# Gated-block kernel: the GpSimd stage that adds the residual in the feed-forward pipeline is rescheduled relative to the other stages

A Trainium2 kernel in raw Bass, reviewed for correctness before it was run.

## The reference

~~~python
import numpy as np
import jax
import jax.numpy as jnp
def _softmax(x, axis=-1):
    return jax.nn.softmax(x, axis=axis)
def _gelu(x):
    return jax.nn.gelu(x, approximate=True)
def _silu(x):
    return jax.nn.silu(x)
def _sigmoid(x):
    return jax.nn.sigmoid(x)
def _layernorm(x, axis=-1, eps=1e-05):
    m = jnp.mean(x, axis=axis, keepdims=True)
    v = jnp.var(x, axis=axis, keepdims=True)
    return (x - m) / jnp.sqrt(v + eps)
def _scatter_add(tgt, idx, src, axis=0):
    return tgt.at[idx].add(src)
def _segment_sum(src, seg, n):
    return jax.ops.segment_sum(src, seg, n)
kernel_name = 'mk_flamingo_gated_d1_seqx_r4_5f485a'
def setup_inputs(seed: int=0):
    np.random.seed(seed)
    _w = jnp.asarray
    def _rec_inputs():
        import jax
        import jax.numpy as jnp
        _rk = jax.random.key(seed)
        x = -0.0003929 + 0.9999 * jax.random.normal(jax.random.fold_in(_rk, 1), (4, 512, 1024), jnp.float32)
        _lenS = 512 - jax.random.randint(jax.random.fold_in(_rk, 7), (4,), 0, max(1, 512 // 4) + 1, jnp.int32)
        _lenS2 = 64 - jax.random.randint(jax.random.fold_in(_rk, 8), (4,), 0, max(1, 64 // 4) + 1, jnp.int32)
        _ctx_4096P = jax.random.normal(jax.random.fold_in(_rk, 11), (4, 16, 1024), jnp.float32)
        _ctx_4096c = jax.random.dirichlet(jax.random.fold_in(_rk, 511), 0.3 * jnp.ones((16,), jnp.float32), (4, 64))
        _ctx_4096t = jnp.einsum('bsk,bkd->bsd', _ctx_4096c, _ctx_4096P)
        _ctx_4096t = _ctx_4096t * jax.lax.rsqrt(jnp.mean(jnp.square(_ctx_4096t)) + 1e-12) * 0.953939
        ctx_4096 = 2.81802e-05 + 1.00001 * (_ctx_4096t + 0.3 * jax.random.normal(jax.random.fold_in(_rk, 611), (4, 64, 1024), jnp.float32))
        _g = jax.random.normal(jax.random.fold_in(_rk, 9001), (2, 1), jnp.float32)
        _g = jnp.sign(_g) * jnp.maximum(jnp.abs(_g), 1.0) + (_g == 0) * 1.0
        g_xattn = _g[0]
        g_ffn = _g[1]
        return (x, ctx_4096, g_xattn, g_ffn)
    x, ctx_4096, g_xattn, g_ffn = _rec_inputs()
    def _L0_xattn_setup():
        import jax, jax.numpy as jnp
        import numpy as np
        EMB_DIM = 1024
        NHEADS = 32
        KVHEADS = 8
        HEAD_DIM = 128
        ROPE_BASE = 10000.0
        def _rope(x):
            B, H, S, D = x.shape
            inv_freq = 1.0 / ROPE_BASE ** (jnp.arange(0, D, 2, dtype=jnp.float32) / D)
            ang = jnp.arange(S, dtype=jnp.float32)[:, None] * inv_freq[None, :]
            cos = jnp.concatenate([jnp.cos(ang), jnp.cos(ang)], axis=-1)
            sin = jnp.concatenate([jnp.sin(ang), jnp.sin(ang)], axis=-1)
            x1, x2 = (x[..., :D // 2], x[..., D // 2:])
            rot = jnp.concatenate([-x2, x1], axis=-1)
            return x * cos + rot * sin
        key = jax.random.key(seed)
        ks = jax.random.split(key, 7)
        B, S = (2, 512)
        std_qk = EMB_DIM ** (-0.5)
        std_vd = (1.0 / (EMB_DIM * NHEADS * HEAD_DIM) ** 0.5) ** 0.5
        return {'q': jax.random.normal(ks[0], (B, S, EMB_DIM), jnp.float32), 'k': jax.random.normal(ks[1], (B, S, EMB_DIM), jnp.float32), 'v': jax.random.normal(ks[2], (B, S, EMB_DIM), jnp.float32), 'Wq': jax.random.normal(ks[3], (NHEADS * HEAD_DIM, EMB_DIM), jnp.float32) * std_qk, 'Wk': jax.random.normal(ks[4], (KVHEADS * HEAD_DIM, EMB_DIM), jnp.float32) * std_qk, 'Wv': jax.random.normal(ks[5], (KVHEADS * HEAD_DIM, EMB_DIM), jnp.float32) * std_vd, 'Wd': jax.random.normal(ks[6], (EMB_DIM, NHEADS * HEAD_DIM), jnp.float32) * std_vd}
    _L0_xattn_all = _L0_xattn_setup()
    _L0_xattn_in = {k: v for k, v in _L0_xattn_all.items() if k in ('Wq', 'Wk', 'Wv', 'Wd')}
    del _L0_xattn_all
    def _L0_ffn_setup():
        import jax, jax.numpy as jnp
        import numpy as np
        H = 1024
        I = 512
        SWIGLU_LIMIT = 10.0
        QMAX = 127.0
        def _quantize_weight(w):
            s = jnp.maximum(jnp.max(jnp.abs(w), axis=1) / QMAX, 1e-08)
            q = jnp.clip(jnp.round(w / s[:, None]), -QMAX, QMAX)
            return (q.astype(jnp.float32), s.astype(jnp.float32))
        def _dynamic_quant(x, inv_smooth):
            xs = x.astype(jnp.float32) * inv_smooth
            scale = jnp.maximum(jnp.max(jnp.abs(xs), axis=-1, keepdims=True) / QMAX, 1e-08)
            q = jnp.clip(jnp.round(xs / scale), -QMAX, QMAX)
            return (q, scale)
        def _quant_gemm(q, x_scale, w_q, w_scale):
            acc = q @ w_q.T
            return acc * x_scale * w_scale[None, :]
        key = jax.random.key(seed)
        ks = jax.random.split(key, 4)
        x = jax.random.normal(ks[0], (2, 1024, H), dtype=jnp.float32)
        w_gate, s_wgate = _quantize_weight(jax.random.normal(ks[1], (I, H)) * 0.02)
        w_up, s_wup = _quantize_weight(jax.random.normal(ks[2], (I, H)) * 0.02)
        w_down, s_wdown = _quantize_weight(jax.random.normal(ks[3], (H, I)) * 0.02)
        inv_gate = jnp.ones((H,), jnp.float32)
        inv_up = jnp.ones((H,), jnp.float32)
        inv_inter = jnp.ones((I,), jnp.float32)
        return {'x': x, 'w_gate': w_gate, 's_wgate': s_wgate, 'w_up': w_up, 's_wup': s_wup, 'w_down': w_down, 's_wdown': s_wdown, 'inv_gate': inv_gate, 'inv_up': inv_up, 'inv_inter': inv_inter}
    _L0_ffn_all = _L0_ffn_setup()
    _L0_ffn_in = {k: v for k, v in _L0_ffn_all.items() if k in ('w_gate', 's_wgate', 'w_up', 's_wup', 'w_down', 's_wdown', 'inv_gate', 'inv_up', 'inv_inter')}
    del _L0_ffn_all
    return {'x': x, 'ctx_4096': ctx_4096, 'g_xattn': g_xattn, 'g_ffn': g_ffn, 'L0_xattn_Wq': _L0_xattn_in['Wq'], 'L0_xattn_Wk': _L0_xattn_in['Wk'], 'L0_xattn_Wv': _L0_xattn_in['Wv'], 'L0_xattn_Wd': _L0_xattn_in['Wd'], 'L0_ffn_w_gate': _L0_ffn_in['w_gate'], 'L0_ffn_s_wgate': _L0_ffn_in['s_wgate'], 'L0_ffn_w_up': _L0_ffn_in['w_up'], 'L0_ffn_s_wup': _L0_ffn_in['s_wup'], 'L0_ffn_w_down': _L0_ffn_in['w_down'], 'L0_ffn_s_wdown': _L0_ffn_in['s_wdown'], 'L0_ffn_inv_gate': _L0_ffn_in['inv_gate'], 'L0_ffn_inv_up': _L0_ffn_in['inv_up'], 'L0_ffn_inv_inter': _L0_ffn_in['inv_inter']}
def reference(x, ctx_4096, g_xattn, g_ffn, L0_xattn_Wq, L0_xattn_Wk, L0_xattn_Wv, L0_xattn_Wd, L0_ffn_w_gate, L0_ffn_s_wgate, L0_ffn_w_up, L0_ffn_s_wup, L0_ffn_w_down, L0_ffn_s_wdown, L0_ffn_inv_gate, L0_ffn_inv_up, L0_ffn_inv_inter):
    import jax
    import jax.numpy as jnp
    def _L0_xattn_ref(q, k, v, Wq, Wk, Wv, Wd):
        import jax, jax.numpy as jnp
        import numpy as np
        EMB_DIM = 1024
        NHEADS = 32
        KVHEADS = 8
        HEAD_DIM = 128
        ROPE_BASE = 10000.0
        def _rope(x):
            B, H, S, D = x.shape
            inv_freq = 1.0 / ROPE_BASE ** (jnp.arange(0, D, 2, dtype=jnp.float32) / D)
            ang = jnp.arange(S, dtype=jnp.float32)[:, None] * inv_freq[None, :]
            cos = jnp.concatenate([jnp.cos(ang), jnp.cos(ang)], axis=-1)
            sin = jnp.concatenate([jnp.sin(ang), jnp.sin(ang)], axis=-1)
            x1, x2 = (x[..., :D // 2], x[..., D // 2:])
            rot = jnp.concatenate([-x2, x1], axis=-1)
            return x * cos + rot * sin
        B, Sq, _ = q.shape
        Skv = k.shape[1]
        queries = (q @ Wq.T).reshape(B, Sq, NHEADS, HEAD_DIM).transpose(0, 2, 1, 3)
        keys = (k @ Wk.T).reshape(B, Skv, KVHEADS, HEAD_DIM).transpose(0, 2, 1, 3)
        values = (v @ Wv.T).reshape(B, Skv, KVHEADS, HEAD_DIM).transpose(0, 2, 1, 3)
        queries = _rope(queries)
        keys = _rope(keys)
        exp = NHEADS // KVHEADS
        keys = jnp.repeat(keys, exp, axis=1)
        values = jnp.repeat(values, exp, axis=1)
        scale = HEAD_DIM ** (-0.5)
        scores = jnp.einsum('bhqd,bhkd->bhqk', queries, keys) * scale
        causal = jnp.tril(jnp.ones((Sq, Skv), dtype=bool))
        scores = jnp.where(causal[None, None], scores, jnp.finfo(scores.dtype).min)
        attn = jax.nn.softmax(scores, axis=-1)
        ctx = jnp.einsum('bhqk,bhkd->bhqd', attn, values)
        ctx = ctx.transpose(0, 2, 1, 3).reshape(B, Sq, NHEADS * HEAD_DIM)
        return ctx @ Wd.T
    def _L0_ffn_ref(x, w_gate, s_wgate, w_up, s_wup, w_down, s_wdown, inv_gate, inv_up, inv_inter):
        import jax, jax.numpy as jnp
        import numpy as np
        H = 1024
        I = 512
        SWIGLU_LIMIT = 10.0
        QMAX = 127.0
        def _quantize_weight(w):
            s = jnp.maximum(jnp.max(jnp.abs(w), axis=1) / QMAX, 1e-08)
            q = jnp.clip(jnp.round(w / s[:, None]), -QMAX, QMAX)
            return (q.astype(jnp.float32), s.astype(jnp.float32))
        def _dynamic_quant(x, inv_smooth):
            xs = x.astype(jnp.float32) * inv_smooth
            scale = jnp.maximum(jnp.max(jnp.abs(xs), axis=-1, keepdims=True) / QMAX, 1e-08)
            q = jnp.clip(jnp.round(xs / scale), -QMAX, QMAX)
            return (q, scale)
        def _quant_gemm(q, x_scale, w_q, w_scale):
            acc = q @ w_q.T
            return acc * x_scale * w_scale[None, :]
        orig_shape = x.shape
        x_flat = x.reshape(-1, H).astype(jnp.bfloat16)
        qg, sg = _dynamic_quant(x_flat, inv_gate)
        qu, su = _dynamic_quant(x_flat, inv_up)
        gate_out = _quant_gemm(qg, sg, w_gate, s_wgate)
        up_out = _quant_gemm(qu, su, w_up, s_wup)
        inter = jax.nn.silu(gate_out) * up_out
        inter = jnp.clip(inter, -SWIGLU_LIMIT, SWIGLU_LIMIT).astype(jnp.bfloat16)
        qi, si = _dynamic_quant(inter, inv_inter)
        out = _quant_gemm(qi, si, w_down, s_wdown)
        return out.reshape(orig_shape)
    x = x + jnp.tanh(g_xattn[0]) * _L0_xattn_ref(_layernorm(x, axis=-1), ctx_4096, ctx_4096, L0_xattn_Wq, L0_xattn_Wk, L0_xattn_Wv, L0_xattn_Wd)
    x = x + jnp.tanh(g_ffn[0]) * _L0_ffn_ref(_layernorm(x, axis=-1), L0_ffn_w_gate, L0_ffn_s_wgate, L0_ffn_w_up, L0_ffn_s_wup, L0_ffn_w_down, L0_ffn_s_wdown, L0_ffn_inv_gate, L0_ffn_inv_up, L0_ffn_inv_inter)
    return x
_drawn_inputs = setup_inputs
def setup_inputs(seed=0):
    import zlib
    import numpy as np
    out = dict(_drawn_inputs(seed))
    spreads = {'L0_ffn_inv_gate': (1.0, 0.6),
     'L0_ffn_inv_up': (1.0, 0.598),
     'L0_ffn_inv_inter': (1.0, 0.6)}
    factors = {'L0_ffn_s_wgate': 4.703, 'L0_ffn_s_wup': 5.322, 'L0_ffn_s_wdown': 4.502}
    for name, (base, spread) in spreads.items():
        noise = np.random.default_rng([zlib.crc32(name.encode()), seed]).standard_normal(out[name].shape)
        drawn = base * np.exp(spread * noise) if base else spread * noise
        out[name] = jnp.asarray(drawn.astype(out[name].dtype))
    for name, factor in factors.items():
        out[name] = (out[name] * factor).astype(out[name].dtype)
    return out
~~~

## The kernel before

This version passed the check below.

Parts that the change does not touch are left out, as marked.

~~~python
from contextlib import ExitStack
import numpy as np
import concourse.bass as bass
from concourse import mybir
F32 = mybir.dt.float32
F32R = mybir.dt.float32r
BF16 = mybir.dt.bfloat16
ACT = mybir.ActivationFunctionType
ALU = mybir.AluOpType
AX_X = mybir.AxisListType.X
P = 128
BATCH, SEQ, DIM = 4, 512, 1024
HEADS, KV_HEADS, HD, KEYS = 32, 8, 128, 64
FFN = 512
HALVES = 2
EC = DIM // P
FC = FFN // P
HTOK = BATCH * SEQ // HALVES
HTILES = HTOK // P
TILES = HALVES * HTILES
PTILES = SEQ // P
HKEYS = BATCH * KEYS // HALVES
PAIRS = HEADS // 2
UPP = HTILES // 2
GROUPS = KV_HEADS
UPG = 2 * UPP
UNITS = PAIRS * UPP
CH = 512
KVC = 256
KVB = 2 * DIM // KVC
SMALL = 3 * KVB + 12
GAP = 18688 - 17408 - 1024 - 18
SCALE = float(HD) ** -0.5
EPS = 1e-5
MAGIC = 12582912.0
QMAX = 127.0
LIMIT = 10.0
MASKED = -3.0e38
C_ID, C_COS, C_SIN, C_MASK, C_KCOS, C_KSIN = 0, 128, 128 + 4 * 128, 128 + 8 * 128, 192 + 8 * 128, 320 + 8 * 128
C_ATT = C_KCOS
C_ALL = C_KSIN + 128
def constants():
# ... lines 43 to 52 left out
    t[:, C_KCOS:C_KSIN] = np.tile(cos[:KEYS], (2, 1))
    t[:, C_KSIN:] = np.tile(sin[:KEYS], (2, 1))
    return t
def gated_block(nc, x, ctx_t, g_att, g_ffn, wq_t, wk_t, wv_t, wd_t, wg_t, wu_t, wo_t,
                s_gate, s_up, s_down, inv_gate, inv_up, inv_inter, consts, out):
    kv_dram = nc.dram_tensor("kv_scratch", (HALVES * GROUPS, P, 3, HKEYS), F32, kind="Internal").ap()
    x1_dram = nc.dram_tensor("x1_scratch", (TILES, P, DIM), F32, kind="Internal").ap()
    root = ExitStack()
    with root:
        def sem(name):
            return root.enter_context(nc.semaphore(name))
        def sb(stack, name, shape, dt):
            return stack.enter_context(nc.sbuf_tensor(name, [P] + shape, dt))
# ... lines 66 to 76 left out
        psum = root.enter_context(nc.psum_tensor("psum", [P, 8 * CH], F32))
# ... lines 78 to 170 left out
        xa_in = [sem("xa_in0"), sem("xa_in1")]
        xb_in = [sem("xb_in0"), sem("xb_in1")]
        y_done, xg_done, xu_done = sem("y_done"), sem("xg_done"), sem("xu_done")
        amax_done, imax_done = sem("amax_done"), sem("imax_done")
# ... lines 175 to 180 left out
        ti_ps, qi_done, dn_ps = sem("ti_ps"), sem("qi_done"), sem("dn_ps")
        ogate_done, r_done, sum2_done = sem("ogate_done"), sem("r_done"), sem("sum2_done")
        out_store = [sem("out_store0"), sem("out_store1")]
        Q_BANK, T_BANK, S_BANK, O_BANK, V_BANK = 0, 2, 3, 4, 6
# ... lines 185 to 200 left out
        def _(sp):
# ... lines 202 to 302 left out
            def run(i, todo, there):
                for s in todo:
# ... lines 305 to 307 left out
                    if there(s - 2):
                        if there(s - 4):
                            sp.wait_ge(sum2_done, i * 2 + (s - 3))
                        sp.dma_start(xb[:, s % 2, :], x1_dram[i * 2 + (s - 2), :, :]).then_inc(xb_in[s % 2], 16)
                    if there(s - 3):
                        sp.wait_ge(sum2_done, i * 2 + (s - 2))
                        sp.dma_start(out[i * 2 + (s - 3), :, :], res[:, (s - 3) % 2, :]).then_inc(out_store[(s - 3) % 2], 16)
            run(0, range(4), lambda n: n >= 0)
            with sp.Fori(2, TILES // 2) as i:
                run(i, range(2), lambda n: True)
            run(0, range(TILES, TILES + 3), lambda n: n < TILES)
            for k in range(2):
                sp.wait_ge(xa_in[k], 16 * (TILES // 2 + 1))
                sp.wait_ge(out_store[k], 16 * (TILES // 2))
        @block.tensor
        def _(pe):
# ... lines 324 to 352 left out
            for half in range(HALVES):
# ... lines 354 to 364 left out
                def run(base, pair0, todo, there):
# ... lines 366 to 430 left out
                    for s in todo:
# ... lines 432 to 456 left out
                        if there(s - 2):
                            outputs(s - 2, 1)
                run(half * UNITS, half * PAIRS, range(UPG), lambda n: n >= 0)
                with pe.Fori(1, GROUPS) as g:
                    run(g * UPG + half * UNITS, g * 2 + half * PAIRS, range(UPG), lambda n: True)
                run(half * UNITS, half * PAIRS, range(UNITS, UNITS + 3), lambda n: n < UNITS)
            def ffn(i, todo, there):
                for s in todo:
                    k = s % 2
# ... lines 466 to 490 left out
                    if there(s):
                        pe.wait_ge(rg_done, i * 2 + (s + 1))
                        for ec in range(EC):
                            ins = pe.transpose(bank(0, 2)[:, ec * P:(ec + 1) * P], xg[:, k, ec * P:(ec + 1) * P], ident)
                        ins.then_inc(tg_ps, 1)
                    if there(s - 2):
                        pe.wait_ge(ri_done, i * 2 + (s - 1))
                        if there(s - 3):
                            pe.wait_ge(r_done, i * 2 + (s - 2))
                        for c in range(FC):
                            ins = pe.transpose(bank(6)[:, c * P:(c + 1) * P], xi[:, k, c * P:(c + 1) * P], ident)
                        ins.then_inc(ti_ps, 1)
                    if there(s):
                        pe.wait_ge(ru_done, i * 2 + (s + 1))
                        for ec in range(EC):
                            ins = pe.transpose(bank(2, 2)[:, ec * P:(ec + 1) * P], xu[:, k, ec * P:(ec + 1) * P], ident)
                        ins.then_inc(tu_ps, 1)
            ffn(0, range(4), lambda n: n >= 0)
            with pe.Fori(2, TILES // 2) as i:
                ffn(i, range(2), lambda n: True)
            ffn(0, range(TILES, TILES + 3), lambda n: n < TILES)
        @block.scalar
        def _(act):
            act.wait_ge(gate_in, 32)
            act.activation(gates[:, :], gates[:, :], ACT.Tanh).then_inc(gate_done, 1)
            act.wait_ge(ctx_in, 16)
            act.activation(ctx_hi[:, :, :], ctx[:, :, :], ACT.Copy).then_inc(ctx_hi_done, 1)
            def kv_copy(m):
                b, kt = m // 2, m % 2
                g0, cols = 2 * (b % (KVB // 2)), slice(kt * P, (kt + 1) * P)
                act.wait_ge(kv_tp, m + 1)
                act.activation(k_all[:, g0:g0 + 2, cols] if m < KVB else v_all[:, 0, g0:g0 + 2, cols],
                               bank(2 + m % 2)[:, 0:KVC].rearrange("p (g k) -> p g k", g=2), ACT.Copy).then_inc(kv_out, 1)
            def split_wq(slot, k, count):
                act.wait_ge(wq_in[k % 2], count * 16)
                act.activation(wq_hi[:, slot, k * CH:(k + 1) * CH], wq_st[:, k % 2, :], ACT.Copy).then_inc(wq_hi_done, 1)
            def split_wd(k, count):
                act.wait_ge(wd_in[k % 2], count * 16)
                act.activation(wd_hi[:, k, :], wd_st[:, k % 2, :], ACT.Copy).then_inc(wd_hi_done, 1)
            for b in range(KVB):
                act.wait_ge(kv_in[b % 2], 16 * (b // 2 + 1))
                if b >= 2:
                    act.wait_ge(kv_ps, 2 * (b - 1))
                act.activation(kv_hi[:, b % 2, :, :], kv_w[:, b % 2, :, :], ACT.Copy).then_inc(kv_hi_done, 1)
                if b >= 2:
                    kv_copy(2 * (b - 2))
                    kv_copy(2 * (b - 2) + 1)
            for m in range(2 * KVB - 4, 2 * KVB):
                kv_copy(m)
            for k in range(4):
                split_wq(0, k, k // 2 + 1)
                split_wd(k, k // 2 + 1)
            act.wait_ge(eps_set, 1)
            def root(n):
                act.wait_ge(stat_done, TILES * n)
                act.activation(newton[:, 0, :], mv[:, :, 1], ACT.Sqrt, bias=eps[:, 0:1]).then_inc(root_done, 1)
            root(1)
            act.wait_ge(kv_store, 16 * 6)
            for half in range(HALVES):
                for t in range(HTILES):
                    act.wait_ge(xt_ps, half * HTILES + t + 1)
                    act.activation(xt_hi[:, :, t * P:(t + 1) * P],
                                   bank(6 * (t % 2), 2).rearrange("p (c n) -> p c n", c=EC), ACT.Copy).then_inc(xt_hi_done, 1)
                def run(base, pair0, todo, there):
                    def copy_values(s, hd):
                        par, n = (s // UPP) % 2, s % UPP
                        if n == 0 and hd == 0 and there(s - UPG):
                            act.wait_ge(o_ps, (base + (s - UPP)) * 4)
                        act.wait_ge(vw_ps, (pair0 + s // UPP) * 4 + (2 * n + hd + 1))
                        cols = slice(n * CH, (n + 1) * CH)
                        for bl in range(2):
                            rows = slice(64 * ((hd + bl) % 2), 64 * ((hd + bl) % 2) + 64)
                            act.activation(vw_hi[rows, par, bl, cols], bank(V_BANK + hd)[rows, :], ACT.Copy).then_inc(vw_hi_done, 1)
                    for s in todo:
                        par, dt = (s // UPP) % 2, s % UPP
                        nxt = pair0 + (s // UPP + 1)
                        if there(s) and dt < 2:
                            copy_values(s, 0)
                        if there(s):
                            if dt == 0 and there(s - UPP):
                                act.wait_ge(q_done, base + s)
                            split_wq(1 - par, dt, nxt * 2 + (dt // 2 + 1))
                        if there(s) and dt >= 2:
                            for k in (2 * dt - 4, 2 * dt - 3):
                                act.wait_ge(vw_ps, (pair0 + s // UPP) * 4 + (k + 1))
                                split_wd(k, nxt * 2 + (k // 2 + 1))
                        if there(s - 2):
                            act.wait_ge(pt_ps, base + (s - 1))
                            act.activation(pt_hi[:, s % 2, :, :], p_turned.rearrange("p (t n) -> p t n", t=2), ACT.Copy).then_inc(pt_hi_done, 1)
                        if there(s - 1):
                            act.wait_ge(qt_ps, base + s)
                            act.activation(q_t[:, :, :], bank(T_BANK).rearrange("p (j n) -> p j n", j=4), ACT.Copy).then_inc(qt_done, 1)
                        if there(s - 1):
                            act.wait_ge(sub_done, base + s)
                            act.activation(prob[:, :, :], prob[:, :, :], ACT.Exp, scale=SCALE).then_inc(exp_done, 1)
                        if there(s) and dt < 2:
                            copy_values(s, 1)
                run(half * UNITS, half * PAIRS, range(UPG), lambda n: n >= 0)
                with act.Fori(1, GROUPS) as g:
                    run(g * UPG + half * UNITS, g * 2 + half * PAIRS, range(UPG), lambda n: True)
                run(half * UNITS, half * PAIRS, range(UNITS, UNITS + 3), lambda n: n < UNITS)
                act.wait_ge(o_done, (half + 1) * UNITS * 4)
                for t in range(HTILES):
                    act.dma_start(x1_dram[half * HTILES + t, :, :], acc[:, t, :]).then_inc(x1_store, 16)
            root(2)
            act.wait_ge(fw_in[0], 16)
            act.activation(wg[:, :, :].rearrange("p c n -> p (c n)"), w_st[:, 0, :], ACT.Copy).then_inc(fw_done, 1)
            act.wait_ge(small_done, SMALL)
            def rows(n, k, at):
                act.wait_ge(xa_in[k], at * 16)
                act.activation(yb[:, k, :], xa[:, k, :], ACT.Identity, scale=rstd2[:, bass.ds(n, 1)],
                               bias=shift2[:, bass.ds(n, 1)]).then_inc(y_done, 1)
            def ffn(i, todo, there):
                for s in todo:
                    k = s % 2
                    if there(s - 1):
                        act.wait_ge(tg_ps, i * 2 + s)
                        act.activation(qg[:, 1 - k, :, :].rearrange("p c n -> p (c n)"), bank(0, 2), ACT.Copy, bias=-MAGIC).then_inc(qg_done, 1)
                    if there(s - 3):
                        act.wait_ge(ti_ps, i * 2 + (s - 2))
                        act.activation(qi[:, (s - 3) % 2, :, :].rearrange("p c n -> p (c n)"), bank(6), ACT.Copy, bias=-MAGIC).then_inc(qi_done, 1)
                    if there(s - 1):
                        act.wait_ge(tu_ps, i * 2 + s)
                        act.activation(qu[:, 1 - k, :, :].rearrange("p c n -> p (c n)"), bank(2, 2), ACT.Copy, bias=-MAGIC).then_inc(qu_done, 1)
                    if there(s + 1):
                        if there(s - 1):
                            act.wait_ge(xu_done, i * 2 + s)
                            act.wait_ge(xg_done, i * 2 + s)
                        rows(i * 2 + (s + 1), 1 - k, i + (s + 1) // 2 + 1)
                    if there(s):
                        act.wait_ge(inv_done, i * 2 + (s + 1))
                        act.activation(xg[:, k, :], xg[:, k, :], ACT.Copy, scale=sc[:, k, 4:5], bias=MAGIC).then_inc(rg_done, 1)
                        act.activation(xu[:, k, :], xu[:, k, :], ACT.Copy, scale=sc[:, k, 5:6], bias=MAGIC).then_inc(ru_done, 1)
                    if there(s - 1):
                        act.wait_ge(go_done, i * 2 + s)
                        act.activation(sl[:, 1 - k, :], go[:, 1 - k, :], ACT.Silu).then_inc(sl_done, 1)
                    if there(s - 2):
                        act.wait_ge(iinv_done, i * 2 + (s - 1))
                        act.activation(xi[:, k, :], xi[:, k, :], ACT.Copy, scale=sc[:, k, 7:8], bias=MAGIC).then_inc(ri_done, 1)
                    if there(s) and s == 1 and not there(-1):
                        act.wait_ge(fw_in[2], 16)
                        act.activation(wo[:, :, :].rearrange("p c n -> p (c n)"), w_st[:, 2, :], ACT.Copy).then_inc(wo_done, 1)
            rows(0, 0, 1)
            ffn(0, range(4), lambda n: n >= 0)
            with act.Fori(2, TILES // 2 - 1) as i:
                ffn(i, range(2), lambda n: True)
            ffn(0, range(TILES - 2, TILES + 3), lambda n: n < TILES)
        @block.gpsimd
        def _(pool):
            def lower(dst, full, hi, done):
                pool.tensor_tensor(dst, full, hi.bitcast(F32), ALU.subtract).then_inc(done, 1)
            pool.wait_ge(ctx_hi_done, 1)
            lower(ctx_lo[:, :, :], ctx[:, :, :], ctx_hi[:, :, :], ctx_lo_done)
            def split_wq(slot, k, done):
                pool.wait_ge(wq_hi_done, done)
                cols = slice(k * CH, (k + 1) * CH)
                lower(wq_lo[:, slot, cols], wq_st[:, k % 2, :], wq_hi[:, slot, cols], wq_lo_done)
            def split_wd(k, done):
                pool.wait_ge(wd_hi_done, done)
                lower(wd_lo[:, k, :], wd_st[:, k % 2, :], wd_hi[:, k, :], wd_lo_done)
            for k in range(4):
                split_wq(0, k, k + 1)
                split_wd(k, k + 1)
            for half in range(HALVES):
                def run(base, pair0, todo, there):
                    for s in todo:
                        par, dt = (s // UPP) % 2, s % UPP
                        if there(s - 1):
                            pool.wait_ge(rope_mul, base + s)
                            pool.tensor_tensor(rot[:, 0, :], rot[:, 0, :], rot[:, 1, :], ALU.add).then_inc(rope_done, 1)
                        if there(s):
                            split_wq(1 - par, dt, (pair0 + (s // UPP + 1)) * 4 + (dt + 1))
                        if there(s) and dt >= 2:
                            for k in (2 * dt - 4, 2 * dt - 3):
                                split_wd(k, (pair0 + (s // UPP + 1)) * 4 + (k + 1))
                run(half * UNITS, half * PAIRS, range(UPG), lambda n: n >= 0)
                with pool.Fori(1, GROUPS) as g:
                    run(g * UPG + half * UNITS, g * 2 + half * PAIRS, range(UPG), lambda n: True)
                run(half * UNITS, half * PAIRS, range(UNITS, UNITS + 3), lambda n: n < UNITS)
            pool.wait_ge(fv_in, 16 * 6)
            def ffn(i, todo, there):
                for s in todo:
                    k = s % 2
                    if there(s - 2):
                        pool.wait_ge(uo_done, i * 2 + (s - 1))
                        pool.wait_ge(sl_done, i * 2 + (s - 1))
                        pool.tensor_tensor(go[:, k, :], sl[:, k, :], uo[:, k, :], ALU.mult).then_inc(it_done, 1)
                    if there(s):
                        if there(s - 2):
                            pool.wait_ge(tu_ps, i * 2 + (s - 1))
                        pool.wait_ge(y_done, i * 2 + (s + 1))
                        pool.tensor_tensor(xu[:, k, :], yb[:, k, :], v_iu[:, :], ALU.mult).then_inc(xu_done, 1)
                    if there(s - 2):
                        pool.wait_ge(ib_done, i * 2 + (s - 1))
                        pool.tensor_tensor(xi[:, k, :], ib[:, k, :], v_ii[:, :], ALU.mult).then_inc(xi_done, 1)
                    if there(s - 3):
                        h = (s - 3) % 2
                        pool.wait_ge(r_done, i * 2 + (s - 2))
                        pool.wait_ge(xb_in[h], (i + (s - 3) // 2) * 16 + 16)
                        pool.tensor_tensor(res[:, h, :], res[:, h, :], xb[:, h, :], ALU.add).then_inc(sum2_done, 1)
            ffn(0, range(4), lambda n: n >= 0)
            with pool.Fori(2, TILES // 2) as i:
                ffn(i, range(2), lambda n: True)
            ffn(0, range(TILES, TILES + 3), lambda n: n < TILES)
        @block.vector
        def _(dve):
            dve.memset(eps[:, 0:1], EPS).then_inc(eps_set, 1)
            def lower(dst, full, hi, done):
                dve.tensor_tensor(dst, full, hi.bitcast(F32), ALU.subtract).then_inc(done, 1)
            dve.wait_ge(kcst_in, 16)
            kcos = kcst[:, 0:HD].unsqueeze(1).broadcast_to([P, 2, HD])
            ksin = kcst[:, HD:2 * HD].unsqueeze(1).broadcast_to([P, 2, HD])
            chain = 0
            def kv_rows(m):
                nonlocal chain
                dve.wait_ge(kv_ps, m + 1)
                if m >= 1:
                    dve.wait_ge(kv_tp, m)
                if m >= KVB:
                    dve.tensor_copy(kv_a[:, :], bank(m % 2)[:, 0:KVC]).then_inc(kv_dve, 1)
                    return
                src, a, b = (v.rearrange("p (g d) -> p g d", g=2) for v in (bank(m % 2)[:, 0:KVC], kv_a[:, :], kv_b[:, :]))
                dve.tensor_tensor(a, src, kcos, ALU.mult).then_inc(small_done, 1)
                for d, e in ((slice(0, 64), slice(64, 128)), (slice(64, 128), slice(0, 64))):
                    dve.tensor_tensor(b[:, :, d], src[:, :, e], ksin[:, :, d], ALU.mult).then_inc(small_done, 1)
                chain += 3
                dve.wait_ge(small_done, chain)
                dve.tensor_tensor(kv_a[:, :], kv_a[:, :], kv_b[:, :], ALU.add).then_inc(kv_dve, 1)
            def kv_low(m):
                b, kt = m // 2, m % 2
                g0, cols = 2 * (b % (KVB // 2)), slice(kt * P, (kt + 1) * P)
                dve.wait_ge(kv_out, m + 1)
                lower(v_all[:, 1, g0:g0 + 2, cols], bank(2 + m % 2)[:, 0:KVC].rearrange("p (g k) -> p g k", g=2),
                      v_all[:, 0, g0:g0 + 2, cols], kv_out_lo)
            def statistics(parts, src):
                for n in range(2):
                    ins = dve.bn_stats(stat[:, 2 * parts + n, :], src[:, n * CH:(n + 1) * CH])
                ins.then_inc(part_done, 1)
            def aggregate(t):
                dve.bn_aggr(mv[:, t, :], stat[:, 2 * t:2 * t + 2, :]).then_inc(stat_done, 1)
            def reciprocal_root(n, done, at):
                dve.wait_ge(root_done, n)
                dve.reciprocal(newton[:, 1, :], newton[:, 0, :]).then_inc(small_done, 1)
                dve.wait_ge(small_done, at + 1)
                dve.tensor_tensor(newton[:, 2, :], newton[:, 1, :], newton[:, 1, :], ALU.mult).then_inc(small_done, 1)
                dve.wait_ge(small_done, at + 2)
                dve.scalar_tensor_tensor(out=newton[:, 2, :], in0=mv[:, :, 1], scalar=eps[:, 0:1], in1=newton[:, 2, :],
                                         op0=ALU.add, op1=ALU.mult).then_inc(small_done, 1)
                dve.wait_ge(small_done, at + 3)
                dve.tensor_scalar(newton[:, 2, :], newton[:, 2, :], -0.5, 1.5, ALU.mult, ALU.add).then_inc(small_done, 1)
                dve.wait_ge(small_done, at + 4)
                dve.tensor_tensor(done, newton[:, 1, :], newton[:, 2, :], ALU.mult).then_inc(small_done, 1)
            def row_statistics(tile):
                if tile < HTILES:
                    dve.wait_ge(x_in[tile], 16)
                    statistics(tile, acc[:, tile, :])
                else:
                    dve.wait_ge(xs_in[tile % 2], 16 * ((tile - HTILES) // 2 + 1))
                    statistics(tile, xn[:, tile % 2, :])
            for b in range(KVB + 1):
                if b < KVB:
                    dve.wait_ge(kv_hi_done, b + 1)
                    if b >= 2:
                        dve.wait_ge(kv_ps, 2 * (b - 1))
                    lower(kv_lo[:, b % 2, :, :], kv_w[:, b % 2, :, :], kv_hi[:, b % 2, :, :], kv_lo_done)
                for m in (2 * b - 2, 2 * b - 1):
                    if m >= 0:
                        kv_rows(m)
                    if m - 2 >= KVB:
                        kv_low(m - 2)
                if b >= 1:
                    row_statistics(b - 1)
                if b >= 3:
                    row_statistics(HTILES + b - 3)
            kv_low(2 * KVB - 2)
            kv_low(2 * KVB - 1)
            row_statistics(TILES - 2)
            row_statistics(TILES - 1)
            dve.wait_ge(part_done, TILES)
            for t in range(TILES):
                aggregate(t)
            dve.wait_ge(stat_done, TILES)
            dve.tensor_copy(mean1[:, :], mv[:, :, 0]).then_inc(small_done, 1)
            reciprocal_root(1, rstd1[:, :], 3 * KVB + 1)
            dve.wait_ge(small_done, 3 * KVB + 6)
            for half in range(HALVES):
                def normalise(t):
                    tile = half * HTILES + t
                    if half == 0:
                        if t >= 2:
                            dve.wait_ge(xt_ps, t - 1)
                        src = acc[:, t, :]
                    else:
                        dve.wait_ge(xl_in[t], 16)
                        src = rows_of(half, t)
                    dve.tensor_scalar(rows_of(half, t), src, mean1[:, tile:tile + 1], rstd1[:, tile:tile + 1],
                                      ALU.subtract, ALU.mult).then_inc(xn_done, 1)
                normalise(0)
                normalise(1)
                for t in range(HTILES):
                    dve.wait_ge(xt_hi_done, half * HTILES + t + 1)
                    lower(xt_lo[:, :, t * P:(t + 1) * P], bank(6 * (t % 2), 2).rearrange("p (c n) -> p c n", c=EC),
                          xt_hi[:, :, t * P:(t + 1) * P], xt_lo_done)
                    if t + 2 < HTILES:
                        normalise(t + 2)
                if half == 1:
                    for t in range(HTILES):
                        statistics(t, acc[:, t, :])
                def run(base, pair0, todo, there):
                    def rope(n):
                        pt = 2 * (n % 2)
                        src = bank(Q_BANK + n % 2).rearrange("p (t h d) -> p t h d", t=2, h=2)
                        cos = cst[:, C_COS + pt * HD:C_COS + (pt + 2) * HD].rearrange("p (t d) -> p t d", t=2)
                        sin = cst[:, C_SIN + pt * HD:C_SIN + (pt + 2) * HD].rearrange("p (t d) -> p t d", t=2)
                        dve.wait_ge(q_done, base + (n + 1))
                        if there(n - 1):
                            dve.wait_ge(qt_ps, base + n)
                        to = [rot[:, j, :].rearrange("p (t h d) -> p t h d", t=2, h=2) for j in range(2)]
                        dve.tensor_tensor(to[0], src, cos.unsqueeze(2).broadcast_to([P, 2, 2, HD]), ALU.mult)
                        for a in range(2):
                            d, e = slice(64 * a, 64 * a + 64), slice(64 - 64 * a, 128 - 64 * a)
                            ins = dve.tensor_tensor(to[1][:, :, :, d], src[:, :, :, e],
                                                    sin[:, :, d].unsqueeze(2).broadcast_to([P, 2, 2, 64]), ALU.mult)
                        ins.then_inc(rope_mul, 1)
                    def softmax_a(n):
                        dve.wait_ge(s_done, base + (n + 1))
                        if n % 2 == 0:
                            view = scores[:, 0:P].rearrange("p (h k) -> p h k", h=2)
                            dve.tensor_tensor(view, view, cst[:, C_MASK:C_MASK + KEYS].unsqueeze(1).broadcast_to([P, 2, KEYS]),
                                              ALU.add).then_inc(mask_done, 1)
                            dve.wait_ge(mask_done, pair0 * 2 + (n // 2 + 1))
                        view = scores.rearrange("p (s k) -> p s k", s=4)
                        dve.tensor_reduce(red[:, 0, :], view, AX_X, ALU.max).then_inc(max_done, 1)
                        dve.wait_ge(max_done, base + (n + 1))
                        dve.tensor_tensor(prob[:, :, :], view, red[:, 0, :].unsqueeze(2).broadcast_to([P, 4, KEYS]),
                                          ALU.subtract).then_inc(sub_done, 1)
                    def softmax_b(n):
                        dve.wait_ge(exp_done, base + (n + 1))
                        dve.tensor_reduce(red[:, 1, :], prob[:, :, :], AX_X, ALU.add).then_inc(sum_done, 1)
                        dve.wait_ge(sum_done, base + (n + 1))
                        dve.reciprocal(red[:, 2, :], red[:, 1, :]).then_inc(rcp_done, 1)
                        dve.wait_ge(rcp_done, base + (n + 1))
                        dve.scalar_tensor_tensor(out=prob[:, :, :], in0=prob[:, :, :], scalar=gates[:, 0:1],
                                                 in1=red[:, 2, :].unsqueeze(2).broadcast_to([P, 4, KEYS]),
                                                 op0=ALU.mult, op1=ALU.mult).then_inc(p_done, 1)
                    def add(n, c):
                        tile, cols = 2 * (n % UPP) + c // 2, slice((c % 2) * CH, (c % 2 + 1) * CH)
                        dve.wait_ge(o_ps, (base + n) * 4 + (c + 1))
                        src = bank(O_BANK + c % 2)
                        if n < UPP and first and c % 2 == 0:
                            dve.wait_ge(x_in[tile], 16 * (half + 1))
                        dve.tensor_tensor(acc[:, tile, cols], src, acc[:, tile, cols], ALU.add).then_inc(o_done, 1)
                    def low_values(s, hd):
                        par, n = (s // UPP) % 2, s % UPP
                        cols = slice(n * CH, (n + 1) * CH)
                        for bl in range(2):
                            rows = slice(64 * ((hd + bl) % 2), 64 * ((hd + bl) % 2) + 64)
                            dve.wait_ge(vw_hi_done, (pair0 + s // UPP) * 8 + (4 * n + 2 * hd + bl + 1))
                            lower(vw_lo[rows, par, bl, cols], bank(V_BANK + hd)[rows, :], vw_hi[rows, par, bl, cols], vw_lo_done)
                    first = not there(-1)
                    for s in todo:
                        v = there(s) and s % UPP < 2
                        if there(s - 1):
                            rope(s - 1)
                        if there(s - 2):
                            softmax_b(s - 2)
                        if there(s - 3):
                            add(s - 3, 1)
                            add(s - 3, 2)
                        if there(s - 2):
                            dve.wait_ge(pt_hi_done, base + (s - 1))
                            lower(pt_lo[:, s % 2, :, :], p_turned.rearrange("p (t n) -> p t n", t=2), pt_hi[:, s % 2, :, :], pt_lo_done)
                        if there(s - 3):
                            add(s - 3, 3)
                        if v:
                            low_values(s, 0)
                        if there(s - 1):
                            softmax_a(s - 1)
                        if there(s - 2):
                            add(s - 2, 0)
                        if v:
                            low_values(s, 1)
                run(half * UNITS, half * PAIRS, range(UPG), lambda n: n >= 0)
                with dve.Fori(1, GROUPS) as g:
                    run(g * UPG + half * UNITS, g * 2 + half * PAIRS, range(UPG), lambda n: True)
                run(half * UNITS, half * PAIRS, range(UNITS, UNITS + 3), lambda n: n < UNITS)
            dve.wait_ge(o_done, HALVES * UNITS * 4)
            for t in range(HTILES):
                statistics(HTILES + t, acc[:, t, :])
            dve.wait_ge(part_done, 2 * TILES)
            for t in range(TILES):
                aggregate(t)
            at = 3 * KVB + 6
            dve.wait_ge(stat_done, 2 * TILES)
            reciprocal_root(2, rstd2[:, :], at)
            dve.wait_ge(small_done, at + 5)
            dve.scalar_tensor_tensor(out=shift2[:, :], in0=mv[:, :, 0], scalar=-1.0, in1=rstd2[:, :],
                                     op0=ALU.mult, op1=ALU.mult).then_inc(small_done, 1)
            dve.wait_ge(fw_in[1], 16)
# ... lines 890 to 893 left out
            def clip(q, done):
                dve.tensor_scalar(q, q, QMAX, -QMAX, ALU.min, ALU.max).then_inc(done, 1)
            def ffn(i, todo, there):
                for s in todo:
                    k = s % 2
# ... lines 899 to 936 left out
                    if there(s - 3):
# ... lines 938 to 942 left out
                        dve.scalar_tensor_tensor(out=res[:, h, :], in0=bank(6, 2), scalar=gscale[:, h:h + 1], in1=v_sd[:, :],
                                                 op0=ALU.mult, op1=ALU.mult).then_inc(r_done, 1)
                    if there(s - 2):
                        dve.tensor_tensor(gscale[:, k:k + 1], sc[:, k, 6:7], gates[:, 1:2], ALU.mult).then_inc(ogate_done, 1)
                    if there(s - 1):
                        dve.wait_ge(u_ps, i * 2 + s)
                        dve.scalar_tensor_tensor(out=uo[:, 1 - k, :], in0=bank(5), scalar=sc[:, 1 - k, 3:4], in1=v_su[:, :],
                                                 op0=ALU.mult, op1=ALU.mult).then_inc(uo_done, 1)
            ffn(0, range(4), lambda n: n >= 0)
            with dve.Fori(2, TILES // 2) as i:
                ffn(i, range(2), lambda n: True)
            ffn(0, range(TILES, TILES + 3), lambda n: n < TILES)
def kernel(x, ctx_4096, g_xattn, g_ffn, L0_xattn_Wq, L0_xattn_Wk, L0_xattn_Wv, L0_xattn_Wd, L0_ffn_w_gate, L0_ffn_s_wgate,
           L0_ffn_w_up, L0_ffn_s_wup, L0_ffn_w_down, L0_ffn_s_wdown, L0_ffn_inv_gate, L0_ffn_inv_up, L0_ffn_inv_inter):
# ... lines 957 to 974 left out
    aps = [nc.dram_tensor(f"in_{n}", v.shape, mybir.dt.from_np(v.dtype), kind="ExternalInput").ap() for n, v in a.items()]
    out = nc.dram_tensor("out_x", (TILES, P, DIM), F32, kind="ExternalOutput").ap()
# ... lines 977 to 980 left out
~~~

## The change

The last GpSimd stage of the feed-forward pipeline adds the saved residual rows `xb` to the scaled down-projection `res`. It moves from three steps behind the front of the pipeline to four, so GpSimd no longer has to wait in each step for the down-projection that VectorE finishes late in that same step. The slot, the semaphore values and the drain loop are re-derived for the new lag, and the drain gets one more step.

~~~diff
--- before.py
+++ after.py
@@ -682,17 +682,17 @@
                         pool.tensor_tensor(xu[:, k, :], yb[:, k, :], v_iu[:, :], ALU.mult).then_inc(xu_done, 1)
                     if there(s - 2):
                         pool.wait_ge(ib_done, i * 2 + (s - 1))
                         pool.tensor_tensor(xi[:, k, :], ib[:, k, :], v_ii[:, :], ALU.mult).then_inc(xi_done, 1)
-                    if there(s - 3):
-                        h = (s - 3) % 2
-                        pool.wait_ge(r_done, i * 2 + (s - 2))
-                        pool.wait_ge(xb_in[h], (i + (s - 3) // 2) * 16 + 16)
+                    if there(s - 4):
+                        h = s % 2
+                        pool.wait_ge(r_done, i * 2 + (s - 3))
+                        pool.wait_ge(xb_in[h], (i + (s - 4) // 2) * 16 + 16)
                         pool.tensor_tensor(res[:, h, :], res[:, h, :], xb[:, h, :], ALU.add).then_inc(sum2_done, 1)
             ffn(0, range(4), lambda n: n >= 0)
             with pool.Fori(2, TILES // 2) as i:
                 ffn(i, range(2), lambda n: True)
-            ffn(0, range(TILES, TILES + 3), lambda n: n < TILES)
+            ffn(0, range(TILES, TILES + 4), lambda n: n < TILES)
         @block.vector
         def _(dve):
             dve.memset(eps[:, 0:1], EPS).then_inc(eps_set, 1)
             def lower(dst, full, hi, done):
~~~

## The check

The check is the build for the chip, then a run in the instruction-level simulator with its race detector on. The run must end, and the outputs must be finite and agree with the reference within bounds. The ways it can end:

A. it passes
B. a data race: two accesses to the same memory (SBUF, PSUM or DRAM) that nothing orders, a PSUM bank conflict among them
C. a semaphore race: a wait that different increments can meet, or an increment or clear that is not ordered with a wait and can change what the wait sees
D. deadlock or hang: instructions wait on each other for ever, whether the build finds the cycle, the simulator stops, or the run times out
E. NaN or inf turns up in an output or on the way
F. wrong values: finite, but they differ from the reference by more than the check allows
G. a read of memory that was never written or still holds another tile's data, or an access out of bounds
H. the build refuses the kernel: no space, an operand or instruction that the hardware rules do not allow, or a check of the builder such as low-precision accumulation
I. the chip stops the program with an error

## The review, before the run

Notation: step s is the pipeline step and tile n is numbered 0 to 15. The add for tile n used to run at GpSimd step n+3 and now runs at step n+4.

**Coverage.** The prologue `range(4)` does no add. `Fori(2, 8)` adds tiles 2i-4 and 2i-3, which is 0 to 11. The drain `range(TILES, TILES + 4)` adds 12 to 15. That makes sixteen `sum2_done` increments in tile order. At s = 19 no other GpSimd stage is active.

**Indices.** `h = s % 2` is the parity of n. `r_done` is awaited at `i * 2 + (s - 3)` = n+1. `xb_in[h]` is awaited at `(i + (s - 4) // 2) * 16 + 16` = 16(n//2+1). At i=2, s=0 the values are 1 and 16. At s=19 they are 16 and 128, and tile 15 is the eighth load of slot 1.

**xb.** SP reloads the slot with tile s-2 after `sp.wait_ge(sum2_done, i * 2 + (s - 3))`, so tile s-4 has been added. The wait names the tile and stays correct under the new lag.

**res.** SP stores tile s-3 after `sum2_done` reaches s-2. VectorE reuses a `res` slot two tiles later. Its wait lies in the omitted lines before `r_done`, and `out_store` can order it after the store. That store already follows the add.

**Ordering lost from the earlier `r_done` wait.** This is the subtle part. GpSimd overwrites `xi[:, k, :]` for tile s-2 with no direct wait on `ti_ps`, although TensorE transposed tile s-4 from that slot.
- Formerly the `r_done` wait for tile s-4, at the end of step s-1, covered it. Now GpSimd has only seen `r_done` for tile s-5 at that point.
- Step s still begins with `pool.wait_ge(uo_done, i * 2 + (s - 1))`, that is, tile s-2. VectorE issues that `uo` at the end of its step s-1, after the `res` operation of tile s-4.
- That `res` operation reads the down-projection, which depends on `qi`, which depends on `ti_ps`. The transposes are therefore ordered before the overwrite. `ib_done` gives a second path.

**Other GpSimd buffers.** `xu` has its own `tu_ps` wait. In-place `go` follows `sl_done`. ACT reuses `yb` after `xu_done` and `xg_done`. None of these depended on the add.

**Deadlock.** SP at step s now waits for an add that GpSimd performs at the end of step s+1.
- That GpSimd step first needs `y_done` for tile s+1. So `xa` for tile s+1 must be loaded before SP blocks.
- If SP loaded `xa` for tile s only at step s, this would be a cycle: store(s-3), add at GpSimd step s+1, `y_done`(s+1), `xa` load at SP step s+1.
- The load is in the three omitted lines. The final `sp.wait_ge(xa_in[k], 16 * (TILES // 2 + 1))` requires nine loads per slot, 18 in all, while ACT consumes tile n at count n//2+1. The two surplus loads per pair of slots come at the end.
- This matches two primed loads plus 16 in the run, a prefetch of tile s+2. Tile s+1 then arrives from SP step s-1.
- At the first blocking store, SP step 3, GpSimd step 4 needs `xa` tile 4 and `xb` tile 0. Both were issued at SP step 2.

The remaining needs of GpSimd step s+1 are `tu_ps`, `sl` and `uo` of tile s-1, `ib` of tile s-1, and `r_done` and `xb` of tile s-3. They come from TensorE step s-1, ACT step s, VectorE steps up to s+1 and SP step s-1.

VectorE step s+1 may wait for the store of tile s-4. SP does that at step s-1, after GpSimd step s. No cycle closes.

At the end, SP's store of tile 15 at s=18 waits for `sum2_done` 16, which GpSimd's added step 19 supplies.

**Values.** The add has the same operands and dtype, so the numerics do not change. No shape, PSUM use or allocation changes.

The place that deserves the least trust is SP's omitted `xa` load, because the extra lag uses up prefetch distance there.

Chances: A 0.89, B 0.03, C 0.01, D 0.05, E 0.003, F 0.01, G 0.004, H 0.002, I 0.001.

Forecast: A.

## The result

The version passed the check.

## Which parts matter

Each of these was run through the same check:

- the change without its part at lines 686 to 689 (from `if there(s - 3):`) of the kernel before: passed the check
- the change without its part at lines 694 to 694 (from `ffn(0, range(TILES, TILES + 3), lambda n: n < TILES)`) of the kernel before: deadlocked ("DeadlockException: Deadlock detected! / simulate(): machine quiescent with 5 timeline(s) still parked — deadlock: /   core 0 I-540: parked on SemWait { wait: SyncWait { sync_type: semaphore, id: 218, ant_name: Some("sum2_done"), wait_mode: sem_ge_imm, wait_value: Some(16), wait_reg: None }, receive_overhead_ns: 0 }")

## Why

Numbering: step s is the pipeline step, and tiles run from 0 to 15. The GpSimd add of tile n moves from step n+3 to step n+4.

**Count of adds.** `ffn(0, range(4), lambda n: n >= 0)` reaches no tile under `if there(s - 4):`. The loop `pool.Fori(2, TILES // 2)` runs i = 2 to 7 and adds tiles 2i-4 and 2i-3, which are 0 to 11. `ffn(0, range(TILES, TILES + 4), lambda n: n < TILES)` adds 12 to 15 at steps 16 to 19. Sixteen increments of `sum2_done` result, in tile order.

The runs decide this part. With the add moved but the drain left at `range(TILES, TILES + 3)`, GpSimd's last step is 18, which adds tile 14, so `sum2_done` stops at 15. In SP's code, the store of tile 15 at step 18 first executes `sp.wait_ge(sum2_done, i * 2 + (s - 2))` with i = 0, which asks for 16. No later GpSimd step supplies it. The tool shows a waiter on `sum2_done` with `wait_value: Some(16)`, and this is the only printed wait on `sum2_done` for that value.

The longer drain without the moved add passed. At step 19 every printed guard of the old body, including `there(s - 3)` = `there(16)`, is false, so that step issues nothing.

**Slot and wait values.** `h = s % 2` has the parity of tile s-4. At i = 2, s = 0 the waits are `r_done` 1 and `xb_in[0]` 16. At i = 2, s = 1 they are 2 and 16 on slot 1. At step 19 with i = 0 they are 16 and 128, which is tile 15 as eighth load of slot 1.

Leaving `(s - 3) // 2` in the `xb_in` wait would ask for 32 at i = 2, s = 1. That is tile 3's load, which SP issues at step 5. At step 4, earlier in its code, SP waits for `sum2_done` 2 before storing tile 1, and this very add would supply that increment. The two would deadlock (not run).

**Reuse of `xb`.** From step 4 on, SP loads tile s-2 only after `sp.wait_ge(sum2_done, i * 2 + (s - 3))`, so tile s-4 in the same slot has been added. The wait names a tile, not a step, and so survives the new lag. It also keeps at most one load per `xb_in` semaphore in flight.

**Reuse of `xi`.** The old `r_done` wait also told GpSimd that tile s-4 had been transposed out of the `xi` slot, which step s rewrites. The moved wait covers only tile s-5 by then. A printed path remains. At its step s-1 ACT waits on `ti_ps` for tile s-4, and later in that step it issues the Silu of tile s-2 with `then_inc(sl_done, 1)`. GpSimd executes `pool.wait_ge(sl_done, i * 2 + (s - 1))` as the second wait of step s, ahead of its write of `xi`.

**Distance to SP.** At step s SP waits for an add made at GpSimd step s+1. Before that add, the step needs `y_done` for tile s+1 while such a tile is left, hence its `xa` load. The load must therefore come earlier in SP's code than the store of tile s-3. The complete version ran to its end, so no cycle closes there.

**Not settled.** The exact `xa` prefetch distance and VectorE's wait before it rewrites `res` are in lines left out; the passing run covers them only as a whole. The message counts five parked timelines and prints one. No timing is shown, so a gain in speed is open.

## On a chip

The pass says nothing of speed: the Trainium skill's "SBUF — State Buffer" page says that a GpSimd operation reading SBUF and a VectorE operation with two SBUF inputs or in a two-port mode exclude each other for a whole instruction, so moving the add may help or cost time. That the result holds under a chip's engine timing rests on the semaphore waits in the code; no chip run is shown.

## The review in hindsight

The forecast was right. The deciding steps were the coverage count and the line "SP's store of tile 15 at s=18 waits for `sum2_done` 16, which GpSimd's added step 19 supplies". The run without the longer drain parked on exactly that value.

The review also found the side effect of the moved `r_done` wait on `xi`, which is easily missed. Its proof there was looser than necessary. It went through `uo_done` and the down-projection, part of which lies in lines left out, and added "`ib_done` gives a second path" without a line to show it. The printed ACT code closes the question directly: the `ti_ps` wait for tile s-4 precedes the Silu of tile s-2 in the same ACT step, and GpSimd waits on that `sl_done`.

The `xa` prefetch of two tiles was inferred from the final count of nine loads per slot, and the review marked it as its least trusted place. The run agrees that the load comes early enough, but does not show the distance.

## What to carry to other kernels

When a stage of a software pipeline is moved back by one step, count its increments over prologue, loop and drain against the largest value any other engine waits for; here a drain one step short left `sum2_done` at 15 against a wait for 16 and deadlocked. Re-derive slot parity and every semaphore value at the first loop trip and the last drain step. Then list what the moved wait used to order besides its own operands, and find another line that still orders it.
